# A change to a kernel

A Trainium2 kernel in raw Bass. Each change is traced through the code before it is run; then its result is given, and at the end why.

## The inputs

From the reference program:

~~~python
kernel_name = 'mk_seq_preln_d2_jaxref_r4_36dde3'
~~~

The reference program's inputs, by name, type and shape:

~~~text
L0_attn_x: float32 [4, 1024, 256]
L0_attn_Wq: float32 [256, 1024]
L0_attn_Wk: float32 [256, 1024]
L0_attn_Wv: float32 [256, 1024]
L0_attn_Wbeta: float32 [256, 16]
L0_attn_b_beta: float32 [16]
L0_attn_Wout: float32 [1024, 256]
L0_ffn_Wr: float32 [256, 8]
L0_ffn_W1: float32 [8, 256, 1024]
L0_ffn_W2: float32 [8, 1024, 256]
L1_attn_q_w: float32 [16, 64, 256]
L1_attn_q_b: float32 [16, 1, 64]
L1_attn_k_w: float32 [16, 64, 256]
L1_attn_k_b: float32 [16, 1, 64]
L1_attn_v_w: float32 [16, 64, 256]
L1_attn_v_b: float32 [16, 1, 64]
L1_attn_l_w: float32 [256, 1024]
L1_attn_l_b: float32 [1, 256]
L1_ffn_gate_w: float32 [256, 8]
L1_ffn_gate_b: float32 [8]
L1_ffn_w1: float32 [8, 256, 1024]
L1_ffn_b1: float32 [8, 1024]
L1_ffn_w2: float32 [8, 1024, 256]
L1_ffn_b2: float32 [8, 256]
~~~

## The kernel

This version passes the check below. Parts that the changes do not touch are left out, as marked.

~~~python
import numpy as np
from contextlib import ExitStack
# ... lines 3 to 8 stand in the diff
ALU = mybir.AluOpType
ACT = mybir.ActivationFunctionType
AX = mybir.AxisListType
P = 128
B, S, D = 4, 1024, 256
H, DH = 16, 64
HP = H // 2
KD = D // P
C = 64
NCH = S // C
SUB = 16
LEVELS = 2
LN_EPS = 1e-5
NORM_EPS = 1e-12
SQ_EPS = NORM_EPS * NORM_EPS
C_ID = 0
C_ID2 = C_ID + P
# ... lines 26 to 31 left out
C_TRI = C_SAME + P
C_ONE = C_TRI + P
C_EXP = C_ONE + P
C_RANK = C_EXP + 8
C_ALL = C_RANK + 8
def shape_constants():
    c = np.zeros((P, C_ALL), np.float32)
    row = np.arange(P)[:, None]
    c[:, C_ID:C_ID + P] = row == np.arange(P)[None]
    s, t = row % C, np.arange(C)[None]
    c[:, C_ID2:C_ID2 + C] = s == t
    for l in range(LEVELS):
        size = SUB << l
        same = s // (2 * size) == t // (2 * size)
        c[:, C_LVL + l * C:C_LVL + (l + 1) * C] = same & (t // size % 2 == 1) & (s // size % 2 == 0)
    c[:, C_CAUSAL:C_CAUSAL + C] = -1.0 * (s <= t)
    c[:, C_OWN:C_OWN + C] = -1.0 * ((s // SUB == t // SUB) & (s < t))
    c[:, C_SEL:C_SEL + SUB] = row % SUB == np.arange(SUB)[None]
    c[:, C_BLK:C_BLK + C // SUB] = s // SUB == np.arange(C // SUB)[None]
    c[:, C_SAME:C_SAME + P] = row // SUB == np.arange(P)[None] // SUB
    c[:, C_TRI:C_TRI + P] = row <= np.arange(P)[None]
    c[:, C_ONE:C_ONE + P] = 1.0
    c[:, C_EXP:C_EXP + 8] = np.arange(8)[None]
    c[:, C_RANK:C_RANK + 8] = 8 - np.arange(8)[None]
    return c
# ... lines 57 to 63 stand in the diff
    nc.all_engine_barrier()
class Counts:
    def __init__(self, eng, name, n=3):
        self.eng, self.regs = eng, [eng.alloc_register(f"{name}_count{i}") for i in range(n)]
    def __call__(self, *values):
        for reg, value in zip(self.regs, values):
            self.eng.reg_mov(reg, value)
        return self.regs[:len(values)]
def delta_layer(nc, consts, x, Wq, Wk, Wv, Wbeta, b_beta, Wout, x1):
    held = []
    with ExitStack() as ctx:
        def sb(name, shape, dt=F32):
            return ctx.enter_context(nc.sbuf_tensor("dl_" + name, shape, dt))
        def sem(name):
            held.append(nc.alloc_semaphore(name="dl_" + name))
            return held[-1]
        bank = [ctx.enter_context(nc.psum_tensor(f"dl_bank{i}", [P, 512], F32)) for i in range(8)]
        BG, BP, BSP, BX, BTX, BXT = (0, 1), (2, 3), (4, 5), (0, 1), (2, 3), (4, 5)
        BXN, BBETA, BK, BV, BQ, BKT = 7, 7, (6, 7), (6, 7), (6, 7), (6, 7)
        BR, BU, BO, BN, BY = (6, 7), (6, 7), 6, 7, 6
        cst = sb("cst", [P, C_TRI])
        wq, wk, wv = (sb(n, [P, KD, H * DH]) for n in ("wq", "wk", "wv"))
        wout = sb("wout", [P, HP, D])
        wbeta = sb("wbeta", [P, KD, H])
        bbeta = sb("bbeta", [P, HP])
        x_ln = sb("x_ln", [P, 2, D])
        x_res = sb("x_res", [P, 2, D])
        y = sb("y", [P, 2, D])
        bn = sb("bn", [P, 2, 6])
        mv = sb("mv", [P, 2, 2])
        std = sb("std", [P, 2])
        eps = sb("eps", [P, 1])
        rstd = sb("rstd", [P, 2])
        xn = sb("xn", [P, 2, D])
        xc = sb("xc", [P, 2, KD, P])
        z = sb("z", [P, B, HP])
        ez = sb("ez", [P, B, HP])
        ez1 = sb("ez1", [P, B, HP])
        beta = sb("beta", [P, B, HP])
        sq = sb("sq", [P, 2, HP, DH])
        ss = sb("ss", [P, B, HP])
        ssc = sb("ssc", [P, B, HP])
        kn = sb("kn", [P, B, HP])
        rkn = sb("rkn", [P, B, HP])
        K = sb("K", [P, B, HP, DH])
        V = sb("V", [P, B, HP, DH])
        QT = sb("QT", [P, HP, B, C])
        KT = sb("KT", [P, B, HP, C])
        PT = sb("PT", [P, B, HP, C])
# ... lines 113 to 117 left out
        part = sb("part", [P, SUB, 2 * HP, SUB])
# ... lines 119 to 122 left out
        X = sb("X", [P, 2, HP, C])
        N = sb("N", [P, B, HP, DH])
        R = sb("R", [P, B, HP, DH])
        U = sb("U", [P, B, HP, DH])
        OT = sb("OT", [P, HP, B, C])
        weights, state0 = sem("weights"), sem("state0")
        x_in, r_in, stored = ([sem(f"{n}{u}") for u in range(2)] for n in ("x_in", "r_in", "stored"))
        stats, moments, std_ok, rstd_ok, xn_ok, xt_ps, xc_ok = map(
            sem, ("stats", "moments", "std_ok", "rstd_ok", "xn_ok", "xt_ps", "xc_ok"))
        beta_ps, z_ok, ez_ok, ez1_ok, beta_ok = map(sem, ("beta_ps", "z_ok", "ez_ok", "ez1_ok", "beta_ok"))
        k_ps, sq_ok, ss_ok, ssc_ok, kn_ok, rkn_ok, k_ok = map(
            sem, ("k_ps", "sq_ok", "ss_ok", "ssc_ok", "kn_ok", "rkn_ok", "k_ok"))
        v_ps, v_ok, q_ps, q_ok, kt_ps, kt_ok = map(sem, ("v_ps", "v_ok", "q_ps", "q_ok", "kt_ps", "kt_ok"))
        g_ps, g_ok, p_ps, p_ok, bt_ok = map(sem, ("g_ps", "g_ok", "p_ps", "p_ok", "bt_ok"))
        gm_ok, own_ok, spread_ok, coef_ps, coef_ok, column, ts_ok, tn_ps, tn_ok = map(
            sem, ("gm_ok", "own_ok", "spread_ok", "coef_ps", "coef_ok", "column", "ts_ok", "tn_ps", "tn_ok"))
        x_ps, xx_ok, tx_ps, t_ok, xt2_ps, tt_ok = map(sem, ("x_ps", "xx_ok", "tx_ps", "t_ok", "xt2_ps", "tt_ok"))
        r_ps, r_ok, u_ps, u_ok, o_ps, o_ok, n_ps, n_ok = map(
            sem, ("r_ps", "r_ok", "u_ps", "u_ok", "o_ps", "o_ok", "n_ps", "n_ok"))
        y_ps, y_ok = sem("y_ps"), sem("y_ok")
        start_counts(nc, held)
        ident = cst[:, C_ID:C_ID + P]
# ... lines 145 to 151 left out
        def over_pairs(m):
            return m.unsqueeze(1).broadcast_to([P, HP, C])
# ... lines 154 to 165 left out
        def last(c, u):
# ... lines 167 to 177 left out
        def _(sp):
            def load(dst, c, u, done):
                for h in range(2):
                    sp.dma_start(dst[C * h:C * h + C, u], x[2 * u + h, bass.ts(c, C), :]).then_inc(done[u], 16)
            load(x_ln, 0, 0, x_in)
            load(x_ln, 0, 1, x_in)
            sp.dma_start(cst[:], consts[:, 0:C_TRI]).then_inc(weights, 16)
            sp.dma_start(wk[:], Wk.rearrange("(k p) n -> p k n", p=P)).then_inc(weights, 16)
            sp.dma_start(wbeta[:], Wbeta.rearrange("(k p) n -> p k n", p=P)).then_inc(weights, 16)
            for h in range(2):
                sp.dma_start(bbeta[C * h:C * h + C, :], b_beta.rearrange("(a h) -> h a", h=2)[h:h + 1, :]
                             .broadcast_to([C, HP]), allow_slow_non_contiguous=True).then_inc(weights, 16)
            sp.dma_start(wv[:], Wv.rearrange("(k p) n -> p k n", p=P)).then_inc(weights, 16)
            sp.dma_start(wq[:], Wq.rearrange("(k p) n -> p k n", p=P)).then_inc(weights, 16)
            sp.dma_start(wout[:], Wout.rearrange("(a p) n -> p a n", p=P)).then_inc(weights, 16)
            def store(c, u):
                sp.wait_ge(y_ok, c * 2 + (u + 1 + START))
                for h in range(2):
                    sp.dma_start(x1[2 * u + h, bass.ts(c, C), :], y[C * h:C * h + C, u]).then_inc(stored[u], 16)
            load(x_res, 0, 0, r_in)
            load(x_res, 0, 1, r_in)
            with sp.Fori(0, NCH - 1) as c:
                for u in range(2):
                    sp.wait_ge(xn_ok, c * 2 + (u + 1 + START))
# ... lines 202 to 204 left out
            for u in range(2):
                store(NCH - 1, u)
                sp.wait_ge(stored[u], NCH * 32 + START)
# ... lines 208 to 225 left out
        def _(act):
# ... lines 227 to 258 left out
            def pair_block(c, u, state=True, front=True):
# ... lines 260 to 262 left out
                before, after = ((c - 1, 1), (c, 1)) if u == 0 else ((c, 0), (c + 1, 0))
# ... lines 264 to 316 left out
        def _(dve):
            counts = Counts(dve, "dl")
# ... lines 319 to 470 left out
        def _(pe):
# ... lines 472 to 485 left out
            def turn_x(c, u):
                at = counts(c * 2 + (u + 1 + START), c * 4 + (2 * u - 2 + START))
                pe.wait_ge(weights, ALL_WEIGHTS)
                pe.wait_ge(xn_ok, at[0])
                if not first(c, u):
                    pe.wait_ge(n_ok, at[1])
                for k in range(KD):
                    last = pe.transpose(bank[BXN][:, k * P:(k + 1) * P], xn[:, u, k * P:(k + 1) * P], ident)
                last.then_inc(xt_ps, 1)
# ... lines 495 to 623 left out
            def project(c, u):
                pe.wait_ge(o_ok, c * 4 + (2 * u + 2 + START))
                for a in range(HP):
                    last = pe.matmul(bank[BY][:, 0:D], OT[:, a, 2 * u:2 * u + 2].rearrange("p b t -> p (b t)"),
                                     wout[:, a], start=(a == 0), stop=(a == HP - 1))
                last.then_inc(y_ps, 1)
# ... lines 630 to 658 left out
            def pair_block(c, u, state=True, front=True):
                before, after = ((c - 1, 1), (c, 1)) if u == 0 else ((c, 0), (c + 1, 0))
# ... lines 661 to 670 left out
E_N = 8
F = 1024
NT = B * S // P
GT = 4
def expert_layer(nc, name, consts, x, Wr, br, W1, b1, W2, b2, cap, keeps_dropped, out, slots, answers):
# ... lines 676 to 682 left out
    held = []
    with ExitStack() as ctx:
        def sb(n, shape, dt=F32):
            return ctx.enter_context(nc.sbuf_tensor(f"{name}_{n}", shape, dt))
        def sem(n):
            held.append(nc.alloc_semaphore(name=f"{name}_{n}"))
            return held[-1]
        bank = [ctx.enter_context(nc.psum_tensor(f"{name}_bank{i}", [P, 512], F32)) for i in range(8)]
        cst = sb("cst", [P, C_ALL])
        wr = sb("wr", [P, KD, E_N])
        bias_r = sb("bias_r", [P, E_N])
        x_all = sb("x_all", [P, NT, D])
        xn_all = sb("xn_all", [P, NT, D])
        xn = sb("xn", [P, GT, D])
        bn = sb("bn", [P, GT, 6])
        mv = sb("mv", [P, GT, 2])
        eps = sb("eps", [P, 1])
        std = sb("std", [P, GT])
        rstd = sb("rstd", [P, GT])
        xT = sb("xT", [P, GT, KD, P])
# ... lines 703 to 721 left out
        const_in, x_in, zeroed, zero_ok, eps_ok = map(sem, ("const_in", "x_in", "zeroed", "zero_ok", "eps_ok"))
        w_in = [sem("w_in0"), sem("w_in1")]
        stats, moments, std_ok, rstd_ok, xn_ok, xn_kept, xT_ps, xT_ok, lg_ps, lg_ok = map(
            sem, ("stats", "moments", "std_ok", "rstd_ok", "xn_ok", "xn_kept", "xT_ps", "xT_ok", "lg_ps", "lg_ok"))
# ... lines 726 to 729 left out
        mixed, out_ok, stored = map(sem, ("mixed", "out_ok", "stored"))
        fetched = [sem(f"fetched{g}") for g in range(NT // GT)]
        ident = cst[:, C_ID:C_ID + P]
        N_CONST = 2 + (3 if biased else 0)
        x_t = x.rearrange("b s d -> (b s) d").rearrange("(n p) d -> p n d", p=P)
        out_t = out.rearrange("b s d -> (b s) d").rearrange("(n p) d -> p n d", p=P)
# ... lines 736 to 790 left out
        def _(act):
            counts = Counts(act, name)
# ... lines 793 to 806 left out
            with act.Fori(0, E_N // 2) as i:
# ... lines 808 to 812 left out
                for u in range(2):
                    e = i * 2 + u
                    for n, (f, q) in enumerate(blocks):
# ... lines 816 to 819 left out
                        if biased:
                            act.activation(dst, bank[2 + n % 4][:, 0:half], ACT.Gelu_apprx_tanh,
                                           bias=b1_sb[:, e, f:f + 1]).then_inc(h_act, 1)
# ... lines 823 to 825 left out
        def _(dve):
            counts = Counts(dve, name)
# ... lines 828 to 832 left out
            with dve.Fori(0, NT // GT) as g:
# ... lines 834 to 846 left out
                for j in range(GT):
                    dve.tensor_scalar(xn[:, j], x_all[:, g * GT + j], mv[:, j, 0:1], rstd[:, j:j + 1],
                                      ALU.subtract, ALU.mult).then_inc(xn_ok, 1)
                dve.wait_ge(lg_ps, g + 1)
                if biased:
                    dve.tensor_tensor(logit[:, bass.ts(g, GT)],
                                      bank[6][:, 0:GT * E_N].rearrange("p (j e) -> p j e", j=GT),
                                      bias_r[:].unsqueeze(1).broadcast_to([P, GT, E_N]), ALU.add).then_inc(lg_ok, 1)
# ... lines 855 to 862 left out
            top, esum, prob, rank, pos, kept, factor, dropped, slot, sin, sout, _ = (v[:] for v in per_token)
# ... lines 864 to 894 left out
            with dve.Fori(0, E_N // 2) as i:
                for u in range(2):
                    e = i * 2 + u
                    for j in range(nrow):
                        dve.wait_ge(rT_ps, e * nrow + j + 1)
                        dve.tensor_copy(rowsT[:, :, j * rp:(j + 1) * rp],
                                        bank[j % 2][:, 0:KD * rp].rearrange("p (k t) -> p k t", k=KD)).then_inc(rT_ok, 1)
# ... lines 902 to 909 left out
                    for j in range(nrow):
                        dve.wait_ge(a_ps, e * nrow + j + 1)
                        dve.tensor_copy(ans[:, j], bank[6 + j % 2][0:rp, 0:D]).then_inc(a_ok, 1)
            for t in range(NT):
                if t % GT == 0:
                    dve.wait_ge(fetched[t // GT], 16 * GT)
                if keeps_dropped:
                    dve.scalar_tensor_tensor(got[:, t], got[:, t], factor[:, t:t + 1], x_all[:, t],
                                             ALU.mult, ALU.add).then_inc(mixed, 1)
                    dve.wait_ge(mixed, t + 1)
                    dve.scalar_tensor_tensor(got[:, t], xn_all[:, t], dropped[:, t:t + 1], got[:, t],
                                             ALU.mult, ALU.add).then_inc(out_ok, 1)
                else:
                    dve.scalar_tensor_tensor(got[:, t], got[:, t], factor[:, t:t + 1], x_all[:, t],
                                             ALU.mult, ALU.add).then_inc(out_ok, 1)
        @block.tensor
        def _(pe):
            counts = Counts(pe, name)
            pe.wait_ge(const_in, 16 * N_CONST)
            with pe.Fori(0, NT // GT) as g:
                for u in range(2):
                    pe.wait_ge(xn_ok, g * GT + 2 * u + 2)
                    pe.wait_ge(xT_ok, g * 2)
                    for j in range(2):
                        for k in range(KD):
                            last = pe.transpose(bank[u][:, (j * KD + k) * P:(j * KD + k + 1) * P],
                                                xn[:, 2 * u + j, k * P:(k + 1) * P], ident)
                    last.then_inc(xT_ps, 1)
                pe.wait_ge(xT_ok, g * 2 + 2)
                pe.wait_ge(lg_ok, g)
                for j in range(GT):
                    for k in range(KD):
                        last = pe.matmul(bank[6][:, j * E_N:(j + 1) * E_N], xT[:, j, k], wr[:, k],
                                         start=(k == 0), stop=(k == KD - 1))
                last.then_inc(lg_ps, 1)
            pe.wait_ge(chain, 8)
            oh = route[2][:].rearrange("p t e -> p (t e)")
            pe.matmul(bank[0][:, 0:NT * E_N], cst[:, C_TRI:C_TRI + P], oh, start=True, stop=True).then_inc(count_ps, 1)
            pe.matmul(bank[1][:, 0:NT * E_N], cst[:, C_ONE:C_ONE + P], oh, start=True, stop=True).then_inc(count_ps, 1)
            pe.wait_ge(slot_ok, 2)
            with pe.Fori(0, E_N // 2) as i:
                for u in range(2):
                    e = i * 2 + u
                    pe.wait_ge(rows_in, e * 16 + 16)
                    for j in range(nrow):
                        pe.wait_ge(rT_ok, e * nrow + j - 1 if j >= 2 else e * nrow)
                        for k in range(KD):
                            last = pe.transpose(bank[j % 2][:, k * rp:(k + 1) * rp],
                                                rows[:, u, j, k * P:(k + 1) * P], ident[0:rp, 0:rp])
                        last.then_inc(rT_ps, 1)
                    pe.wait_ge(rT_ok, (e + 1) * nrow)
                    pe.wait_ge(w_in[u], i * 32 + 32)
                    for n, (f, q) in enumerate(blocks):
# ... lines 963 to 968 left out
                        for k in range(KD):
                            last = pe.matmul(bank[2 + n % 4][:, 0:half], w1[:, u, k, f * P:(f + 1) * P],
                                             rowsT[:, k, q * half:(q + 1) * half],
                                             start=(k == 0), stop=(k == KD - 1))
                        last.then_inc(h_ps, 1)
                    for j in range(nrow):
                        at = counts(e * nrow + max(j - 1, 0), (e + 1) * on_act, (e + 1) * (NB - on_act))
                        pe.wait_ge(const_in, 16 * N_CONST)
# ... lines 977 to 980 left out
                        if biased:
                            pe.matmul(bank[6 + j % 2][0:rp, 0:D], cst[0:1, C_ONE:C_ONE + rp], b2_sb[:, e],
                                      start=True, stop=False)
                        for f in range(FT):
                            last = pe.matmul(bank[6 + j % 2][0:rp, 0:D], hid[:, f, j * rp:(j + 1) * rp],
                                             w2[:, u, f], start=(f == 0 and not biased), stop=(f == FT - 1))
                        last.then_inc(a_ps, 1)
    clear(nc, held)
TB = S // P
def attention_layer(nc, consts, x, WqT, WkT, WvT, bq, bk, bv, WoT, bo, out):
    QH = S // 512
    UNITS = 2 * TB
    held = []
    with ExitStack() as ctx:
        def sb(n, shape, dt=F32):
            return ctx.enter_context(nc.sbuf_tensor(f"at_{n}", shape, dt))
        def sem(n):
            held.append(nc.alloc_semaphore(name=f"at_{n}"))
            return held[-1]
# ... lines 1000 to 1012 stand in the diff
        eps = sb("eps", [P, 1])
# ... lines 1014 to 1235 stand in the diff
    def scratch(name, shape):
        return nc.dram_tensor(name, shape, F32, kind="Internal").ap()
    x1, x2, x3 = (scratch(n, [B, S, D]) for n in ("x1", "x2", "x3"))
    cap0, cap1 = int(1.25 * B * S / E_N), 160
    slots0, answers0 = scratch("slots0", [E_N * cap0, D]), scratch("answers0", [E_N * cap0, D])
    slots1, answers1 = scratch("slots1", [E_N * cap1, D]), scratch("answers1", [E_N * cap1, D])
    delta_layer(nc, consts, x, Wq, Wk, Wv, Wbeta, b_beta, Wout, x1)
    expert_layer(nc, "m0", consts, x1, Wr, None, W1, None, W2, None, cap0, True, x2, slots0, answers0)
    attention_layer(nc, consts, x2, WqT, WkT, WvT, bq, bk, bv, WoT, bo, x3)
    expert_layer(nc, "m1", consts, x3, gate_w, gate_b, w1, b1, w2, b2, cap1, False, out, slots1, answers1)
def kernel(**inputs):
    import concourse.bacc as bacc
    from concourse.bass_utils import run_bass_kernel_spmd
    def rows(name):
        a = np.asarray(inputs[name])
        return np.ascontiguousarray(a.reshape(-1, a.shape[-1]).T)
    flat = lambda name: np.ascontiguousarray(np.asarray(inputs[name]).reshape(-1))
    plain = lambda name: np.ascontiguousarray(inputs[name])
    arrays = {"consts": shape_constants()}
# ... lines 1255 to 1264 left out
    args = [nc.dram_tensor(n, a.shape, mybir.dt.from_np(a.dtype), kind="ExternalInput").ap() for n, a in arrays.items()]
    out = nc.dram_tensor("out", (B, S, D), F32, kind="ExternalOutput").ap()
# ... lines 1267 to 1269 left out
~~~

## The check

Each version is built for the chip and then run in the instruction-level simulator with its race detector on. The run must end, and the outputs must be finite and agree with the reference within bounds. A version can fail by a data race, a semaphore race, a deadlock, NaN or inf, wrong values, a read of memory that it has not written, or a refusal by the build. The simulator fills memory that was never written with NaN and refuses most reads of bytes that still belong to an earlier tile.

## Change 1, to the kernel above

~~~diff
--- before.py
+++ after.py
@@ -3,6 +3,7 @@
 import concourse.bass as bass
 from concourse import mybir
 F32 = mybir.dt.float32
+F32R = mybir.dt.float32r
 BF16 = mybir.dt.bfloat16
 I32 = mybir.dt.int32
 U32 = mybir.dt.uint32
@@ -57,7 +58,7 @@
 def clear(nc, held):
     nc.clear_and_free_semaphores(held)
     nc.all_engine_barrier()
-START = 1
+START = 2
 def start_counts(nc, held):
     for s in held:
         nc.sync.sem_inc(s, START)
@@ -1000,13 +1001,15 @@
         score = [ctx.enter_context(nc.psum_tensor(f"at_score{i}", [P, S], F32)) for i in range(2)]
         mix = ctx.enter_context(nc.psum_tensor("at_mix", [P, S], F32))
         bank = [ctx.enter_context(nc.psum_tensor(f"at_bank{i}", [P, 512], F32)) for i in range(2)]
-        cst = sb("cst", [P, C_ONE + P])
-        w = sb("w", [P, 2, 3, KD, P])
+        ident = sb("ident", [P, P])
+        wqk = sb("wqk", [P, 2, 2, KD, P])
+        wv = sb("wv", [P, KD, H * DH])
         wo = sb("wo", [P, HP, D])
         b_q, b_k = sb("b_q", [P, HP]), sb("b_k", [P, HP])
         b_v = sb("b_v", [P, H * DH])
-        b_o = sb("b_o", [1, D])
-        x_all = sb("x_all", [P, TB, D])
+        b_o = sb("b_o", [P, D])
+        x_ln = sb("x_ln", [P, TB, D])
+        x_res = sb("x_res", [P, TB, D])
         xn = sb("xn", [P, TB, D])
         bn = sb("bn", [P, TB, 6])
         mv = sb("mv", [P, TB, 2])
@@ -1014,222 +1017,354 @@
         std = sb("std", [P, TB])
         rstd = sb("rstd", [P, TB])
         xT = sb("xT", [P, KD, S])
-        Q = sb("Q", [P, 2, S])
-        K = sb("K", [P, S])
-        V = sb("V", [P, TB, P])
+        Q = sb("Q", [P, 2, 2, S], F32R)
+        KH = sb("KH", [P, 2, 2, S], F32R)
+        KL = sb("KL", [P, 2, 2, S], F32R)
+        V = sb("V", [P, 2, TB, P])
         E = sb("E", [P, 4, S])
         top, ntop, esum, rsum = (sb(n, [P, 4]) for n in ("top", "ntop", "esum", "rsum"))
         Vs = sb("Vs", [P, 4, DH])
         CT = sb("CT", [P, HP, S])
-        y = sb("y", [P, TB, D])
-        const_in, zero_ok, x_in = map(sem, ("const_in", "zero_ok", "x_in"))
-        y_out = sem("y_out")
-        w_in = [sem("w_in0"), sem("w_in1")]
+        const_in, eps_ok, x_in, r_in, res_ok, stored = map(sem, ("const_in", "eps_ok", "x_in", "r_in", "res_ok", "stored"))
         stats, moments, std_ok, rstd_ok, xn_ok, xT_ps, xT_ok = map(
             sem, ("stats", "moments", "std_ok", "rstd_ok", "xn_ok", "xT_ps", "xT_ok"))
-        q_ps, q_ok, k_ps, k_ok, v_ps, v_ok = map(sem, ("q_ps", "q_ok", "k_ps", "k_ok", "v_ps", "v_ok"))
+        q_ps, qh_ok, ql_ok, k_ps, kh_ok, kl_ok, v_ps, v_ok = map(
+            sem, ("q_ps", "qh_ok", "ql_ok", "k_ps", "kh_ok", "kl_ok", "v_ps", "v_ok"))
         s_ps, top_ok, ntop_ok, e_ok, rsum_ok, vs_ok, c_ps, ct_ok = map(
             sem, ("s_ps", "top_ok", "ntop_ok", "e_ok", "rsum_ok", "vs_ok", "c_ps", "ct_ok"))
         o_ps, y_ok = sem("o_ps"), sem("y_ok")
-        ident = cst[:, C_ID:C_ID + P]
-        N_CONST = 6
+        late_in = sem("late_in")
+        w_in = [sem(f"w_in{u}") for u in range(2)]
+        start_counts(nc, held)
+        ALL_CONST = 16 * 3 + START
+        ALL_LATE = 16 * 4 + START
         x_t = x.rearrange("b (n p) d -> b p n d", p=P)
         out_t = out.rearrange("b (n p) d -> b p n d", p=P)
+        HEAD = [slice(0, DH), slice(DH, P)]
+        def over_pairs(eng, body):
+            def batch(b, last):
+                with eng.Fori(0, HP // 2 - 1) as a2:
+                    for u in range(2):
+                        body(b, a2 * 2 + u, u, b * (HP // 2) + a2, False, False)
+                body(b, HP - 2, 0, b * (HP // 2) + HP // 2 - 1, False, False)
+                body(b, HP - 1, 1, b * (HP // 2) + HP // 2 - 1, not last, last)
+            with eng.Fori(0, B - 1) as b:
+                batch(b, False)
+            batch(B - 1, True)
+        def piece_of(t, turn, end):
+            if end:
+                return []
+            if turn:
+                return {3: [("q", 0), ("q", 1)], 4: [("k", 0)], 5: [("k", 1)], 6: [("v", 0)], 7: [("v", 1)]}.get(t, [])
+            return {1: [("q", 0)], 2: [("q", 1)], 3: [("k", 0)], 4: [("k", 1)], 5: [("v", 0)], 6: [("v", 1)]}.get(t, [])
         block = ctx.enter_context(nc.Block())
         @block.sync
         def _(sp):
-            sp.dma_start(cst[:], consts[:, 0:C_ONE + P]).then_inc(const_in, 16)
+            def weights_of(a, parity):
+                for i, wt in enumerate((WqT, WkT)):
+                    sp.dma_start(wqk[:, parity, i], wt.rearrange("(k p) n -> p k n", p=P)[:, :, bass.ts(a, P)]
+                                 ).then_inc(w_in[parity], 16)
+            sp.dma_start(x_ln[:], x_t[0]).then_inc(x_in, 16)
+            sp.dma_start(ident[:], consts[:, C_ID:C_ID + P]).then_inc(const_in, 16)
+            weights_of(0, 0)
             sp.dma_start(b_q[:], bq.rearrange("(a p) -> p a", p=P), allow_slow_non_contiguous=True).then_inc(const_in, 16)
             sp.dma_start(b_k[:], bk.rearrange("(a p) -> p a", p=P), allow_slow_non_contiguous=True).then_inc(const_in, 16)
-            sp.dma_start(b_v[:], bv.unsqueeze(0).broadcast_to([P, H * DH])).then_inc(const_in, 16)
-            sp.dma_start(b_o[:], bo.unsqueeze(0)).then_inc(const_in, 16)
-            sp.dma_start(wo[:], WoT.rearrange("(a p) d -> p a d", p=P)).then_inc(const_in, 16)
-            with sp.Fori(0, B) as b:
-                sp.wait_ge(y_ok, b * TB)
-                sp.dma_start(x_all[:], x_t[b]).then_inc(x_in, 16)
-                with sp.Fori(0, HP // 2) as a2:
+            sp.dma_start(wv[:], WvT.rearrange("(k p) n -> p k n", p=P)).then_inc(late_in, 16)
+            sp.dma_start(b_v[:], bv.unsqueeze(0).broadcast_to([P, H * DH])).then_inc(late_in, 16)
+            weights_of(1, 1)
+            sp.dma_start(x_res[:], x_t[0]).then_inc(r_in, 16)
+            sp.dma_start(b_o[:], bo.unsqueeze(0).broadcast_to([P, D])).then_inc(late_in, 16)
+            sp.dma_start(wo[:], WoT.rearrange("(a p) d -> p a d", p=P)).then_inc(late_in, 16)
+            def next_weights(n, a, parity):
+                sp.wait_ge(k_ps, n * 2 + 2 + START)
+                weights_of(a, parity)
+            def batch(b, last):
+                with sp.Fori(0, HP // 2 - 1) as a2:
                     for u in range(2):
-                        a = a2 * 2 + u
-                        sp.wait_ge(v_ps, (b * HP + a2 * 2) * 2)
-                        for i, wt in enumerate((WqT, WkT, WvT)):
-                            sp.dma_start(w[:, u, i], wt.rearrange("(k p) n -> p k n", p=P)[:, :, bass.ts(a, P)]
-                                         ).then_inc(w_in[u], 16)
+                        next_weights(b * HP + a2 * 2 + u, a2 * 2 + u + 2, u)
+                if not last:
+                    for u in range(2):
+                        next_weights(b * HP + HP - 2 + u, u, u)
+                    sp.wait_ge(xn_ok, b * TB + TB + START)
+                    sp.dma_start(x_ln[:], x_t[b + 1]).then_inc(x_in, 16)
+                sp.wait_ge(y_ok, b * TB + TB + START)
+                sp.dma_start(out_t[b], x_res[:]).then_inc(stored, 16)
+                sp.wait_ge(stored, b * 16 + 16 + START)
+                if not last:
+                    sp.dma_start(x_res[:], x_t[b + 1]).then_inc(r_in, 16)
+            with sp.Fori(0, B - 1) as b:
+                batch(b, False)
+            batch(B - 1, True)
         @block.gpsimd
         def _(pool):
-            pool.memset(Q[:], 0.0).then_inc(zero_ok, 1)
+            pool.wait_ge(late_in, ALL_LATE)
             with pool.Fori(0, B) as b:
-                pool.wait_ge(y_ok, b * TB + TB)
-                pool.dma_start(out_t[b], y[:]).then_inc(y_out, 16)
-            pool.wait_ge(y_out, 16 * B)
+                pool.wait_ge(r_in, b * 16 + 16 + START)
+                pool.tensor_tensor(x_res[:], x_res[:], b_o[:].unsqueeze(1).broadcast_to([P, TB, D]),
+                                   ALU.add).then_inc(res_ok, 1)
         @block.scalar
         def _(act):
             counts = Counts(act, "at")
-            act.wait_ge(const_in, 16 * N_CONST)
-            act.wait_ge(zero_ok, 2)
-            with act.Fori(0, B) as b:
-                act.wait_ge(moments, b * TB + TB)
+            def root(b):
+                act.wait_ge(moments, b * TB + TB + START)
                 act.activation(std[:], mv[:, :, 1], ACT.Sqrt, bias=eps[:, 0:1]).then_inc(std_ok, 1)
-                for u in range(TB // 2):
-                    act.wait_ge(xT_ps, b * 4 + u + 1)
-                    act.activation(xT[:, :, 2 * u * P:(2 * u + 2) * P].rearrange("p k (j t) -> p k j t", j=2),
-                                   bank[u % 2][:].rearrange("p (k j t) -> p k j t", k=KD, j=2),
-                                   ACT.Copy).then_inc(xT_ok, 1)
-                with act.Fori(0, HP) as a:
-                    n = b * HP + a
-                    for q in range(QH):
-                        at = counts(n * 2 + q + 1)
-                        act.wait_ge(zero_ok, 2)
-                        act.wait_ge(q_ps, at[0])
-                        for h in range(2):
-                            r = slice(DH * h, DH * h + DH)
-                            act.activation(Q[r, h, q * 512:(q + 1) * 512], bank[q][r], ACT.Identity,
-                                           bias=b_q[r, bass.ds(a, 1)]).then_inc(q_ok, 1)
-                    for i in range(UNITS):
-                        act.wait_ge(ntop_ok, n * UNITS + i + 1)
-                        if i >= 4:
-                            act.wait_ge(c_ps, n * TB + i // 2 - 1)
-                        act.activation(E[:, i % 4], score[i % 2][:], ACT.Exp, scale=1.0 / 8.0,
-                                       bias=ntop[:, i % 4:i % 4 + 1], accum_out=esum[:, i % 4:i % 4 + 1]
-                                       ).then_inc(e_ok, 1)
-                    at = counts(n * TB + TB)
-                    act.wait_ge(zero_ok, 2)
-                    act.wait_ge(c_ps, at[0])
-                    act.activation(CT[:, bass.ds(a, 1)].rearrange("p o s -> p (o s)"), mix[:], ACT.Copy).then_inc(ct_ok, 1)
+            def transposed(b, u):
+                act.wait_ge(xT_ps, b * 4 + u + 1 + START)
+                act.activation(xT[:, :, 2 * u * P:(2 * u + 2) * P].rearrange("p k (j t) -> p k j t", j=2),
+                               bank[u % 2][:].rearrange("p (k j t) -> p k j t", k=KD, j=2),
+                               ACT.Copy).then_inc(xT_ok, 1)
+            def high(kind, n, a, parity, q):
+                cols = slice(q * 512, (q + 1) * 512)
+                at = counts(n * 2 + q + 1 + START)
+                act.wait_ge(const_in, ALL_CONST)
+                if kind == "q":
+                    act.wait_ge(q_ps, at[0])
+                    for h in range(2):
+                        act.activation(Q[HEAD[h], parity, h, cols], bank[q][HEAD[h]], ACT.Identity,
+                                       bias=b_q[HEAD[h], bass.ds(a, 1)]).then_inc(qh_ok, 1)
+                if kind == "k":
+                    act.wait_ge(k_ps, at[0])
+                    for h in range(2):
+                        for to in range(2):
+                            act.activation(KH[HEAD[to], parity, h, cols], bank[q][HEAD[h]], ACT.Identity,
+                                           bias=b_k[HEAD[h], bass.ds(a, 1)]).then_inc(kh_ok, 1)
+            def exponentials(n, t, h):
+                i = 2 * t + h
+                act.wait_ge(ntop_ok, n * UNITS + i + 1 + START)
+                act.wait_ge(c_ps, n * TB + t - 1 + START)
+                act.activation(E[:, i % 4], score[h][:], ACT.Exp, scale=1.0 / 8.0,
+                               bias=ntop[:, i % 4:i % 4 + 1], accum_out=esum[:, i % 4:i % 4 + 1]).then_inc(e_ok, 1)
+            def body(b, a, parity, twos, turn, end):
+                n = b * HP + a
+                for t in range(TB):
+                    after = (n, t + 1) if t + 1 < TB else (n + 1, 0)
+                    last = end and t == TB - 1
+                    if not last:
+                        exponentials(*after, 0)
+                    if turn and t == 0:
+                        root(b + 1)
+                    for kind, q in piece_of(t, turn, end):
+                        high(kind, n + 1, 0 if turn else a + 1, 1 - parity, q)
+                    if not last:
+                        exponentials(*after, 1)
+                    if turn and t in (1, 2):
+                        transposed(b + 1, 2 * t - 2)
+                        transposed(b + 1, 2 * t - 1)
+                at = counts(n * TB + TB + START)
+                act.wait_ge(const_in, ALL_CONST)
+                act.wait_ge(c_ps, at[0])
+                act.activation(CT[:, bass.ds(a, 1)].rearrange("p o s -> p (o s)"), mix[:], ACT.Copy).then_inc(ct_ok, 1)
+            act.wait_ge(eps_ok, 1 + START)
+            root(0)
+            for u in range(TB // 2):
+                transposed(0, u)
+            for q in range(QH):
+                high("q", 0, 0, 0, q)
+            for q in range(QH):
+                high("k", 0, 0, 0, q)
+            exponentials(0, 0, 0)
+            exponentials(0, 0, 1)
+            over_pairs(act, body)
         @block.vector
         def _(dve):
             counts = Counts(dve, "at")
-            dve.memset(eps[:], LN_EPS).then_inc(zero_ok, 1)
-            dve.wait_ge(const_in, 16 * N_CONST)
-            with dve.Fori(0, B) as b:
-                dve.wait_ge(x_in, b * 16 + 16)
+            def statistics(b):
+                dve.wait_ge(x_in, b * 16 + 16 + START)
                 for j in range(TB):
-                    dve.bn_stats(bn[:, j], x_all[:, j]).then_inc(stats, 1)
+                    dve.bn_stats(bn[:, j], x_ln[:, j]).then_inc(stats, 1)
                 for j in range(TB):
-                    at = counts(b * TB + j + 1)
-                    dve.wait_ge(const_in, 16 * N_CONST)
+                    at = counts(b * TB + j + 1 + START)
+                    dve.wait_ge(const_in, ALL_CONST)
                     dve.wait_ge(stats, at[0])
                     dve.bn_aggr(mv[:, j], bn[:, j]).then_inc(moments, 1)
-                dve.wait_ge(std_ok, b + 1)
+            def normalise(b):
+                dve.wait_ge(std_ok, b + 1 + START)
                 dve.reciprocal(rstd[:], std[:]).then_inc(rstd_ok, 1)
-                dve.wait_ge(rstd_ok, b + 1)
+                dve.wait_ge(rstd_ok, b + 1 + START)
                 for j in range(TB):
-                    dve.tensor_scalar(xn[:, j], x_all[:, j], mv[:, j, 0:1], rstd[:, j:j + 1],
+                    dve.tensor_scalar(xn[:, j], x_ln[:, j], mv[:, j, 0:1], rstd[:, j:j + 1],
                                       ALU.subtract, ALU.mult).then_inc(xn_ok, 1)
-                with dve.Fori(0, HP) as a:
-                    n = b * HP + a
-                    for q in range(QH):
-                        dve.wait_ge(k_ps, n * 2 + q + 1)
-                        dve.tensor_scalar(K[:, q * 512:(q + 1) * 512], bank[q][:], b_k[:, bass.ds(a, 1)], None,
-                                          ALU.add).then_inc(k_ok, 1)
-                    for q in range(2):
-                        dve.wait_ge(v_ps, n * 2 + q + 1)
-                        dve.tensor_tensor(V[:, 4 * q:4 * q + 4], bank[q][:].rearrange("p (j d) -> p j d", j=4),
-                                          b_v[:, bass.ts(a, P)].unsqueeze(1).broadcast_to([P, 4, P]),
-                                          ALU.add).then_inc(v_ok, 1)
-                    def scale_value(i):
-                        dve.wait_ge(e_ok, n * UNITS + i + 1)
-                        dve.reciprocal(rsum[:, i % 4:i % 4 + 1], esum[:, i % 4:i % 4 + 1]).then_inc(rsum_ok, 1)
-                        dve.wait_ge(rsum_ok, n * UNITS + i + 1)
-                        if i >= 4:
-                            dve.wait_ge(c_ps, n * TB + i // 2 - 1)
-                        if i == 0:
-                            dve.wait_ge(v_ok, n * 2 + 2)
-                        h = i % 2
-                        dve.tensor_scalar(Vs[:, i % 4], V[:, i // 2, DH * h:DH * h + DH], rsum[:, i % 4:i % 4 + 1],
-                                          None, ALU.mult).then_inc(vs_ok, 1)
-                    for i in range(UNITS):
-                        dve.wait_ge(s_ps, n * UNITS + i + 1)
-                        if i == 0:
-                            dve.wait_ge(e_ok, n * UNITS)
-                        dve.tensor_reduce(top[:, i % 4:i % 4 + 1], score[i % 2][:], AX.X, ALU.max).then_inc(top_ok, 1)
-                        dve.wait_ge(top_ok, n * UNITS + i + 1)
-                        dve.tensor_scalar(ntop[:, i % 4:i % 4 + 1], top[:, i % 4:i % 4 + 1], -1.0 / 8.0, None,
-                                          ALU.mult).then_inc(ntop_ok, 1)
-                        if i >= 1:
-                            scale_value(i - 1)
-                    scale_value(UNITS - 1)
-                dve.wait_ge(y_out, b * 16)
+            def low(kind, n, a, parity, q):
+                cols = slice(q * 512, (q + 1) * 512)
+                if kind == "q":
+                    at = counts(n * 4 + 2 * q + 2 + START)
+                    dve.wait_ge(const_in, ALL_CONST)
+                    dve.wait_ge(qh_ok, at[0])
+                    for h in range(2):
+                        dve.scalar_tensor_tensor(Q[HEAD[1 - h], parity, h, cols], bank[q][HEAD[h]],
+                                                 b_q[HEAD[h], bass.ds(a, 1)], Q[HEAD[h], parity, h, cols].bitcast(F32),
+                                                 ALU.add, ALU.subtract).then_inc(ql_ok, 1)
+                if kind == "k":
+                    at = counts(n * 8 + 4 * q + 4 + START)
+                    dve.wait_ge(const_in, ALL_CONST)
+                    dve.wait_ge(kh_ok, at[0])
+                    for h in range(2):
+                        dve.scalar_tensor_tensor(KL[HEAD[h], parity, h, cols], bank[q][HEAD[h]],
+                                                 b_k[HEAD[h], bass.ds(a, 1)], KH[HEAD[h], parity, h, cols].bitcast(F32),
+                                                 ALU.add, ALU.subtract).then_inc(kl_ok, 1)
+                    for h in range(2):
+                        dve.wait_ge(kl_ok, n * 8 + 4 * q + h + 1 + START)
+                        dve.tensor_copy(KL[HEAD[1 - h], parity, h, cols],
+                                        KL[HEAD[h], parity, h, cols].bitcast(F32)).then_inc(kl_ok, 1)
+                if kind == "v":
+                    dve.wait_ge(v_ps, n * 2 + q + 1 + START)
+                    dve.tensor_tensor(V[:, parity, 4 * q:4 * q + 4], bank[q][:].rearrange("p (j d) -> p j d", j=4),
+                                      b_v[:, bass.ts(a, P)].unsqueeze(1).broadcast_to([P, 4, P]),
+                                      ALU.add).then_inc(v_ok, 1)
+            def maximum(n, t, h):
+                i = 2 * t + h
+                dve.wait_ge(s_ps, n * UNITS + i + 1 + START)
+                dve.tensor_reduce(top[:, i % 4:i % 4 + 1], score[h][:], AX.X, ALU.max).then_inc(top_ok, 1)
+                dve.wait_ge(top_ok, n * UNITS + i + 1 + START)
+                dve.tensor_scalar(ntop[:, i % 4:i % 4 + 1], top[:, i % 4:i % 4 + 1], -1.0 / 8.0, None,
+                                  ALU.mult).then_inc(ntop_ok, 1)
+            def scale_values(n, t, parity):
+                i = 2 * t % 4
+                dve.wait_ge(e_ok, n * UNITS + 2 * t + 2 + START)
+                dve.reciprocal(rsum[:, i:i + 2], esum[:, i:i + 2]).then_inc(rsum_ok, 1)
+                dve.wait_ge(rsum_ok, n * TB + t + 1 + START)
+                dve.wait_ge(v_ok, n * 2 + t // 4 + 1 + START)
+                dve.wait_ge(c_ps, n * TB + t - 1 + START)
+                for h in range(2):
+                    dve.tensor_scalar(Vs[:, i + h], V[:, parity, t, HEAD[h]], rsum[:, i + h:i + h + 1],
+                                      None, ALU.mult).then_inc(vs_ok, 1)
+            def add_residual(b):
+                dve.wait_ge(res_ok, b + 1 + START)
                 for j in range(TB):
-                    dve.wait_ge(o_ps, b * TB + j + 1)
-                    dve.tensor_tensor(y[:, j], bank[j % 2][:, 0:D], x_all[:, j], ALU.add).then_inc(y_ok, 1)
+                    dve.wait_ge(o_ps, b * TB + j + 1 + START)
+                    dve.tensor_tensor(x_res[:, j], bank[j % 2][:, 0:D], x_res[:, j], ALU.add).then_inc(y_ok, 1)
+            def body(b, a, parity, twos, turn, end):
+                n = b * HP + a
+                for t in range(TB):
+                    after = (n, t + 1) if t + 1 < TB else (n + 1, 0)
+                    scale_values(n, t, parity)
+                    if not (end and t == TB - 1):
+                        maximum(*after, 0)
+                        maximum(*after, 1)
+                    if turn and t == 0:
+                        statistics(b + 1)
+                    if turn and t == 1:
+                        normalise(b + 1)
+                    for kind, q in piece_of(t, turn, end):
+                        low(kind, n + 1, 0 if turn else a + 1, 1 - parity, q)
+                if turn or end:
+                    add_residual(b)
+            dve.memset(eps[:], LN_EPS).then_inc(eps_ok, 1)
+            dve.wait_ge(const_in, ALL_CONST)
+            statistics(0)
+            normalise(0)
+            for q in range(QH):
+                low("q", 0, 0, 0, q)
+            for q in range(QH):
+                low("k", 0, 0, 0, q)
+            maximum(0, 0, 0)
+            maximum(0, 0, 1)
+            dve.wait_ge(late_in, ALL_LATE)
+            for q in range(QH):
+                low("v", 0, 0, 0, q)
+            over_pairs(dve, body)
         @block.tensor
         def _(pe):
             counts = Counts(pe, "at")
-            pe.wait_ge(const_in, 16 * N_CONST)
-            pe.wait_ge(zero_ok, 2)
-            with pe.Fori(0, B) as b:
-                for u in range(TB // 2):
-                    pe.wait_ge(xn_ok, b * TB + 2 * u + 2)
-                    if u >= 2:
-                        pe.wait_ge(xT_ok, b * 4 + u - 1)
-                    else:
-                        pe.wait_ge(y_ok, b * TB)
+            def turn_x(b, u):
+                if u < 2:
+                    pe.wait_ge(v_ok, b * HP * 2 + u - 1 + START)
+                else:
+                    pe.wait_ge(xT_ok, b * 4 + u - 1 + START)
+                pe.wait_ge(xn_ok, b * TB + 2 * u + 2 + START)
+                for k in range(KD):
+                    for j in range(2):
+                        last = pe.transpose(bank[u % 2][:, (k * 2 + j) * P:(k * 2 + j + 1) * P],
+                                            xn[:, 2 * u + j, k * P:(k + 1) * P], ident[:])
+                last.then_inc(xT_ps, 1)
+            def project(kind, b, n, a, parity, twos, q):
+                if kind == "q":
+                    at = counts(n * 2 + q - 1 + START, b * 4 + 4 + START, b * TB + START)
+                    pe.wait_ge(const_in, ALL_CONST)
+                    pe.wait_ge(w_in[parity], twos * 32 + 32 + START)
+                    pe.wait_ge(v_ok, at[0])
+                    pe.wait_ge(xT_ok, at[1])
+                    pe.wait_ge(y_ok, at[2])
+                if kind == "k":
+                    at = counts(n * 4 + 2 * q + 2 + START)
+                    pe.wait_ge(const_in, ALL_CONST)
+                    pe.wait_ge(ql_ok, at[0])
+                if kind == "v":
+                    at = counts(n * 8 + 4 * q + 2 + START)
+                    pe.wait_ge(const_in, ALL_CONST)
+                    pe.wait_ge(kl_ok, at[0])
+                    for j in range(4):
+                        for k in range(KD):
+                            last = pe.matmul(bank[q][:, j * P:(j + 1) * P], xT[:, k, (4 * q + j) * P:(4 * q + j + 1) * P],
+                                             wv[:, k, bass.ts(a, P)], start=(k == 0), stop=(k == KD - 1))
+                    last.then_inc(v_ps, 1)
+                else:
                     for k in range(KD):
-                        for j in range(2):
-                            last = pe.transpose(bank[u % 2][:, (k * 2 + j) * P:(k * 2 + j + 1) * P],
-                                                xn[:, 2 * u + j, k * P:(k + 1) * P], ident)
-                    last.then_inc(xT_ps, 1)
-                at = counts(b * 4 + 4)
-                pe.wait_ge(const_in, 16 * N_CONST)
-                pe.wait_ge(xT_ok, at[0])
-                with pe.Fori(0, HP // 2) as a2:
-                    for u in range(2):
-                        n = b * HP + a2 * 2 + u
-                        pe.wait_ge(w_in[u], (b * 4 + a2) * 48 + 48)
-                        for q in range(QH):
-                            for k in range(KD):
-                                last = pe.matmul(bank[q][:], w[:, u, 0, k], xT[:, k, q * 512:(q + 1) * 512],
-                                                 start=(k == 0), stop=(k == KD - 1))
-                            last.then_inc(q_ps, 1)
-                        for q in range(QH):
-                            pe.wait_ge(q_ok, n * 4 + 2 * q + 2)
-                            for k in range(KD):
-                                last = pe.matmul(bank[q][:], w[:, u, 1, k], xT[:, k, q * 512:(q + 1) * 512],
-                                                 start=(k == 0), stop=(k == KD - 1))
-                            last.then_inc(k_ps, 1)
-                        for q in range(2):
-                            pe.wait_ge(k_ok, n * 2 + q + 1)
-                            for j in range(4):
-                                for k in range(KD):
-                                    last = pe.matmul(bank[q][:, j * P:(j + 1) * P],
-                                                     xT[:, k, (4 * q + j) * P:(4 * q + j + 1) * P], w[:, u, 2, k],
-                                                     start=(k == 0), stop=(k == KD - 1))
-                            last.then_inc(v_ps, 1)
-                        pe.wait_ge(v_ok, n * 2 + 2)
-                        def scores(i):
-                            if i >= 2:
-                                pe.wait_ge(e_ok, n * UNITS + i - 1)
-                            for q in range(QH):
-                                last = pe.matmul(score[i % 2][:, q * 512:(q + 1) * 512],
-                                                 K[:, (i // 2) * P:(i // 2 + 1) * P],
-                                                 Q[:, i % 2, q * 512:(q + 1) * 512], start=True, stop=True)
-                            last.then_inc(s_ps, 1)
-                        def context(t):
-                            pe.wait_ge(vs_ok, n * UNITS + 2 * t + 2)
-                            if t == 0:
-                                pe.wait_ge(ct_ok, n)
-                            for q in range(QH):
-                                for h in range(2):
-                                    i = (2 * t + h) % 4
-                                    last = pe.matmul(mix[DH * h:DH * h + DH, q * 512:(q + 1) * 512], Vs[:, i],
-                                                     E[:, i, q * 512:(q + 1) * 512],
-                                                     start=(t == 0), stop=(t == TB - 1))
-                            last.then_inc(c_ps, 1)
-                        for t in range(TB):
-                            scores(2 * t)
-                            scores(2 * t + 1)
-                            if t:
-                                context(t - 1)
-                        context(TB - 1)
-                pe.wait_ge(ct_ok, b * HP + HP)
+                        last = pe.matmul(bank[q][:], wqk[:, parity, 0 if kind == "q" else 1, k],
+                                         xT[:, k, q * 512:(q + 1) * 512], start=(k == 0), stop=(k == KD - 1))
+                    last.then_inc(q_ps if kind == "q" else k_ps, 1)
+            def scores(n, t, h, parity):
+                i = 2 * t + h
+                pe.wait_ge(e_ok, n * UNITS + i - 1 + START)
+                if i == 0:
+                    pe.wait_ge(ql_ok, n * 4 + 4 + START)
+                    pe.wait_ge(kl_ok, n * 8 + 8 + START)
+                for part in (KH, KL):
+                    for q in range(QH):
+                        last = pe.matmul(score[h][:, q * 512:(q + 1) * 512], part[:, parity, h, t * P:(t + 1) * P],
+                                         Q[:, parity, h, q * 512:(q + 1) * 512], start=part is KH, stop=part is KL)
+                last.then_inc(s_ps, 1)
+            def context(n, t):
+                pe.wait_ge(vs_ok, n * UNITS + 2 * t + 2 + START)
+                if t == 0:
+                    pe.wait_ge(ct_ok, n + START)
+                for q in range(QH):
+                    for h in range(2):
+                        i = (2 * t + h) % 4
+                        last = pe.matmul(mix[HEAD[h], q * 512:(q + 1) * 512], Vs[:, i],
+                                         E[:, i, q * 512:(q + 1) * 512], start=(t == 0), stop=(t == TB - 1))
+                last.then_inc(c_ps, 1)
+            def output(b, end):
+                pe.wait_ge(ct_ok, b * HP + HP + START)
                 for j in range(TB):
+                    if j == 0:
+                        pe.wait_ge(v_ok, 2 * B * HP + START if end else (b + 1) * HP * 2 + 2 + START)
                     if j >= 2:
-                        pe.wait_ge(y_ok, b * TB + j - 1)
-                    pe.matmul(bank[j % 2][:, 0:D], cst[0:1, C_ONE:C_ONE + P], b_o[:], start=True, stop=False)
+                        pe.wait_ge(y_ok, b * TB + j - 1 + START)
                     for a in range(HP):
                         last = pe.matmul(bank[j % 2][:, 0:D], CT[:, a, j * P:(j + 1) * P], wo[:, a],
-                                         start=False, stop=(a == HP - 1))
+                                         start=(a == 0), stop=(a == HP - 1))
                     last.then_inc(o_ps, 1)
+            def body(b, a, parity, twos, turn, end):
+                n = b * HP + a
+                for t in range(TB):
+                    after = (n, t + 1) if t + 1 < TB else (n + 1, 0)
+                    its = parity if t + 1 < TB else 1 - parity
+                    last = end and t == TB - 1
+                    if not last:
+                        scores(*after, 0, its)
+                    for kind, q in piece_of(t, turn, end):
+                        project(kind, b + 1 if turn else b, n + 1, 0 if turn else a + 1, 1 - parity, twos + parity, q)
+                    if not last:
+                        scores(*after, 1, its)
+                    context(n, t)
+                    if turn and t in (1, 2):
+                        turn_x(b + 1, 2 * t - 2)
+                        turn_x(b + 1, 2 * t - 1)
+                if turn or end:
+                    output(b, end)
+            pe.wait_ge(const_in, ALL_CONST)
+            for u in range(TB // 2):
+                turn_x(0, u)
+            for kind in ("q", "k"):
+                for q in range(QH):
+                    project(kind, 0, 0, 0, 0, 0, q)
+            scores(0, 0, 0, 0)
+            scores(0, 0, 1, 0)
+            pe.wait_ge(late_in, ALL_LATE)
+            for q in range(QH):
+                project("v", 0, 0, 0, 0, 0, q)
+            over_pairs(pe, body)
     clear(nc, held)
 def seq_kernel(nc, consts, x, Wq, Wk, Wv, Wbeta, b_beta, Wout, Wr, W1, W2,
                WqT, bq, WkT, bk, WvT, bv, WoT, bo, gate_w, gate_b, w1, b1, w2, b2, out):
~~~

### Trace

1. The diff, in order.
 - `F32R` is added.
 - `START` goes from 1 to 2. It shifts every wait in `delta_layer` that uses it.
 - Attention buffers: `cst`, `w` and `x_all` give way to `ident`, `wqk`, `wv`, `x_ln` and `x_res`. `Q`, `KH` and `KL` are F32R with two parities, `V` has two parities, and `b_o` is `[P, D]`. `y` is gone.
 - Semaphores: `qh_ok/ql_ok`, `kh_ok/kl_ok`, `eps_ok`, `r_in`, `res_ok`, `stored` and `late_in` come in, and `start_counts` is called.
 - `over_pairs` and `piece_of` interleave the next pair's projections with the present pair's attention on ACT, DVE and PE.
 - SP loads and stores. Pool adds `b_o`.

2. Does `START = 2` upset `delta_layer`? `start_counts` raises each held semaphore by `START` on the sync engine, and a barrier follows. The visible waits carry `START` symbolically: `c * 2 + (u + 1 + START)`, `NCH * 32 + START`. Each shifts with its base. `expert_layer` shows no call and its waits have no `START`. Some delta lines are left out; the visible ones stay consistent.

3. Space per partition: `wqk` 4096, `wv` 8192, `wo` 8192, `b_v` 4096, `b_o` 1024, `ident` 512, `x_ln`+`x_res`+`xn` 24576, `xT` 8192, `Q`+`KH`+`KL` 49152, `V` 8192, `E` 16384, `Vs` 1024, `CT` 32768, small ones about 450. The total is about 166.9 KB against roughly 208 KiB. PSUM is 4+2+2 = 8 banks.

4. Are the split operands legal and right? ACT writes high parts to `Q[HEAD[h], parity, h]` and to both halves of `KH`. `low` computes (bank + bias) − high, with one PSUM tensor, one SBUF tensor and a pointer scalar on the same partitions as that SBUF tensor. The Trainium skill's VectorE page warns about two SBUF tensors in different quadrants; here only one tensor input is in SBUF. `KL` is filled in both halves. Over 128 partitions, `KH` times (q high, q low) plus `KL` times the same gives the full product. Both matmul operands are F32R, with `start=part is KH` and `stop=part is KL`, one group per bank. The arithmetic holds; the skill does not say what the builder demands of float32r.

5. Prologue, START=2. `turn_x(0,0)` waits `v_ok` ≥ 1 and `turn_x(0,1)` waits ≥ 2, both met. For u=2,3, `xT_ok` ≥ 3,4 means the bank was drained. `project("q")` waits `w_in[0]` ≥ 34 (two DMAs), `v_ok` ≥ 1 or 2, `xT_ok` ≥ 6 and `y_ok` ≥ 2: all reachable. `k` waits `ql_ok` ≥ 4, 6; `low` gives two per q. `v` waits `kl_ok` ≥ 4, 8: the two bank readers of q=0 give 4; for q=1, 2+4+2 = 8. The ACT reads of the same bank ended before, since `low` waits for `kh_ok` first. No PSUM overlap appears.

6. Middle trip, batch 0, pair n=2, t=3. PE does `scores(2,4,0)`, waiting `e_ok` ≥ 32+8-1+2, which means exponential i-2 of the same bank is done. `exponentials` waits `c_ps` ≥ n*8+t-1+2, so the context that used `E[:, i % 4]` is done. `Vs` has the same guard. Piece `k0` at t=3 needs `ql_ok` from DVE's `low("q")` at t=1, earlier in DVE's order. `v0` at t=5 needs `kl_ok` from t=3. Pair n+1 writes parity 1-parity, whose last readers were pair n-1's scores, earlier on PE than the `q_ps` that ACT waits for. This part flows.

7. Weights: `next_weights` waits for `k_ps` of pair n before loading pair n+2 into the same parity. The count at use is `(twos + parity) * 32 + 32`: for pair 7 going to batch 1, 3+1 = 4 earlier uses of parity 0, and the fifth load is issued after pair 6's `k_ps`. It is reachable.

8. The batch turn. For b=0 the `Fori(0, B - 1)` body ends with `body(b, HP - 1, 1, ..., not last, last)`, so turn=True. At t=1,2 PE calls `turn_x(1, 0..3)`: `v_ok` ≥ 16-1+2 = 17 and 18, supplied by pair 7's v pieces in body 6; `xT_ok` ≥ 7, 8 from ACT's `transposed(1, ...)`. DVE's `statistics(1)` at t=0 gets `x_in`, which SP issued after pair 7's `k_ps`. All move.

9. At t=3 `piece_of` gives `("q",0), ("q",1)`, and PE calls `project(kind, b + 1 if turn else b, n + 1, ...)`, so the parameter b is 1. Inside, `counts(n * 2 + q - 1 + START, b * 4 + 4 + START, b * TB + START)` loads 17, 10 and 10, and `pe.wait_ge(y_ok, at[2])` asks for `y_ok` ≥ 10. Who raises `y_ok`? Only `add_residual`, eight times per batch. Its value is 2 now, since batch 0's residual has not run. DVE reaches `add_residual(0)` only after all eight t of this body, and its `o_ps` waits need `output(0, end)`, which PE issues after the t loop. PE stands at t=3 before it.

10. Is there another way out? The wait is unconditional for kind "q", and `at[2]` is the third of three registers, so it is really loaded. No earlier PE instruction of batch 0 increments `o_ps`, and `output` itself waits `v_ok` ≥ (b+1)*16+2+START, which needs the blocked projection. ACT stops at `high("q", 8, ...)` on `q_ps`, DVE at `low` on `qh_ok` or at a later `s_ps`, SP at `y_ok`. The circle is closed on every schedule.

11. Remaining places. `x_res` goes load, Pool add (`r_in`), DVE add (`res_ok`), store (`y_ok`), and a reload after `stored`, which is ordered. `x_ln` is reloaded after `xn_ok`. In the non-turn bodies of batch 0, `y_ok` ≥ 2 is met.

12. Weighing: up to batch 0, pair 7, t=3 nothing unordered was found; the risk there is a builder rule on F32R. Then PE waits for `y_ok` = 10, which depends on PE's own later `output(0)`. The forecast is a deadlock in the attention layer.

Verdict before the run: it deadlocks (chance of passing: 4 in 100).

### Result

The version deadlocked.

~~~text
DeadlockException: Deadlock detected!
simulate(): machine quiescent with 18 timeline(s) still parked — deadlock:
  Core 0: PE waits for DVE, DVE waits for PE.
  The program has branches, so an instruction said to be still to come may never run.
  Core 0: PE is stuck at I-10006 (Matmult, kernel.py:1303): at_y_ok (Sem130) is 2 and must be >= 10. DVE I-8155 (TensorTensor, kernel.py:1235) would add 1, but comes 73 instructions after I-8006, where DVE is stuck; 15 more instructions would add to it.
  Core 0: DVE is stuck at I-8006 (TensorReduce, kernel.py:1217): at_s_ps (Sem121) is 123 and must be >= 124. PE I-9100 (Matmult, kernel.py:1314) adds 1 on e
~~~

## Trying a fix

Step 9 found it: PE parks at `at_y_ok` 2 against 10, and DVE's `at_s_ps` 123 against 124 follows. The `y_ok` count needs the batch already output, `b`, while `xT_ok` rightly keeps `b + 1`; a separate argument supplies both.

~~~diff
--- before.py
+++ after.py
@@ -1278,7 +1278,7 @@
                                             xn[:, 2 * u + j, k * P:(k + 1) * P], ident[:])
                 last.then_inc(xT_ps, 1)
-            def project(kind, b, n, a, parity, twos, q):
+            def project(kind, b, n, a, parity, twos, q, done=0):
                 if kind == "q":
-                    at = counts(n * 2 + q - 1 + START, b * 4 + 4 + START, b * TB + START)
+                    at = counts(n * 2 + q - 1 + START, b * 4 + 4 + START, done * TB + START)
                     pe.wait_ge(const_in, ALL_CONST)
                     pe.wait_ge(w_in[parity], twos * 32 + 32 + START)
@@ -1345,5 +1345,5 @@
                         scores(*after, 0, its)
                     for kind, q in piece_of(t, turn, end):
-                        project(kind, b + 1 if turn else b, n + 1, 0 if turn else a + 1, 1 - parity, twos + parity, q)
+                        project(kind, b + 1 if turn else b, n + 1, 0 if turn else a + 1, 1 - parity, twos + parity, q, b)
                     if not last:
                         scores(*after, 1, its)
~~~

At the turn PE now asks for `b * TB + START`, a count it has already seen, so batch 0's pair 7 can finish and `output(0)` follows. Its banks stay guarded: `output` waits for the last `v_ok`, and the next batch's second pair waits for `(b + 1) * TB + START`. No space is added. The risk is in code never reached before: later turns, the last batch and the float32r score values. A pass is likely. Chance of passing: 87 in 100.

The patched version passed the check.

The run confirms that the smaller `y_ok` count frees the turn and that nothing behind it fails the check; the patched version was not run on a chip. The patch cures the fault and gives up no interleaving of the change. One wording of the cause needs correcting: "the batch already output, `b`". At the turn batch `b` is not yet output, and `b * TB` counts the residuals of the batches before it. The new argument `done` supplies only the `y_ok` count; the `xT_ok` count still comes from the unchanged parameter `b`, which is passed as `b + 1` at the turn.

## Why change 1 failed

The rule comes from the code: a wait on one's own later work is never met. Before the change, `pe.wait_ge(y_ok, b * TB)` stood at the top of trip b, after PE had issued the whole output of batch b-1, so the count never lay ahead of PE. A chip would hang too; the Trainium skill's page on debugging hangs lists unsatisfiable semaphore waits as a cause.

The trace in hindsight. The forecast was right. Step 9 decided it, with 17, 10, 10 and `y_ok` at 2, all of which recount correctly; step 10 closed the circle. Its alternative for DVE, "or at a later `s_ps`", is the one the message shows.

Step 2 rested partly on left-out delta lines. That this version and the patched version were built settles step 4's and step 12's doubt over float32r operands for the builder. The pass settles `START = 2` for the check.

To carry over. When a software-pipelined loop issues the next batch's work inside the current batch, recompute every wait that takes a batch index, and check that the engine's own later instructions are not needed to reach its count.
